# A change to a kernel

A Trainium2 kernel in raw Bass for eight cores. Each change is traced through the code before it is run; then its result is given, and at the end why.

## The inputs

From the reference program:

~~~python
kernel_name = 'mk_seq_preln_d1_jaxref_1024_51de8e'
def setup_inputs(seed: int = 0):
    np.random.seed(seed)
    _w = jnp.asarray
    def _L0_attn_setup():
        import jax, jax.numpy as jnp
        import numpy as np
        B, T, D = (1, 2048, 1024)
        H = 16
        HD = D // H
        WINDOW = 128
        NEG = -10000000000.0
        def _mask(t):
            i = jnp.arange(t)[:, None]
            j = jnp.arange(t)[None, :]
            return ((j <= i) & (j >= i - WINDOW)).astype(jnp.float32)
        def _genetic_fitness(g):
            t = g.shape[2]
            dot = jnp.einsum('bhid,bhjd->bhij', g, g)
            nrm = jnp.linalg.norm(g, axis=-1)
            corr = dot / (nrm[..., :, None] * nrm[..., None, :] + 1e-08)
            corr = jnp.nan_to_num(corr, nan=0.0, posinf=1.0, neginf=-1.0)
            m = _mask(t)[None, None]
            corr = corr * m
            corr = (corr + 1.0) / 2.0
            gene_means = jnp.mean(corr, axis=3)
            denom = gene_means + 0.5
            sum_inv = jnp.sum(1.0 / denom, axis=2, keepdims=True)
            gene_fitness = 1.0 / (denom * sum_inv)
            weighted = corr * gene_fitness[..., None]
            masked = weighted * m + (1.0 - m) * NEG
            return jax.nn.softmax(masked, axis=-1)
        key = jax.random.key(seed)
        ks = jax.random.split(key, 7)
        s = 1.0 / np.sqrt(D)
        return {'x': jax.random.normal(ks[0], (B, T, D), jnp.float32), 'Wg': jax.random.normal(ks[1], (D, D), jnp.float32) * s, 'bg': jax.random.normal(ks[2], (D,), jnp.float32) * 0.01, 'Wv': jax.random.normal(ks[3], (D, D), jnp.float32) * s, 'bv': jax.random.normal(ks[4], (D,), jnp.float32) * 0.01, 'Wo': jax.random.normal(ks[5], (D, D), jnp.float32) * s, 'bo': jax.random.normal(ks[6], (D,), jnp.float32) * 0.01}
    _L0_attn_in = _L0_attn_setup()
    def _L0_ffn_setup():
        import jax, jax.numpy as jnp
        import numpy as np
        import math
        BETA = 0.9
        THRESHOLD = 1.0
        NUM_STEPS = 5
        ALPHA = 2.0
        @jax.custom_vjp
        def spike_fn(u):
            return (u > 0).astype(u.dtype)
        def _spike_fwd(u):
            return (spike_fn(u), u)
        def _spike_bwd(u, g):
            s = jnp.pi / 2.0 * ALPHA * u
            return (g * (ALPHA / 2.0) / (1.0 + s * s),)
        spike_fn.defvjp(_spike_fwd, _spike_bwd)
        key = jax.random.key(seed)
        k1, k2, k3 = jax.random.split(key, 3)
        n_embd = 1024
        x = jax.random.normal(k1, (4, 2048, n_embd), dtype=jnp.float32)
        W_fc = jax.random.normal(k2, (4 * n_embd, n_embd), dtype=jnp.float32) / math.sqrt(n_embd)
        W_proj = jax.random.normal(k3, (n_embd, 4 * n_embd), dtype=jnp.float32) / math.sqrt(4 * n_embd)
        return {'x': x, 'W_fc': W_fc, 'W_proj': W_proj}
    _L0_ffn_in = _L0_ffn_setup()
    _d = {
        "L0_attn_x": _L0_attn_in["x"],
        "L0_attn_Wg": _L0_attn_in["Wg"],
        "L0_attn_bg": _L0_attn_in["bg"],
        "L0_attn_Wv": _L0_attn_in["Wv"],
        "L0_attn_bv": _L0_attn_in["bv"],
        "L0_attn_Wo": _L0_attn_in["Wo"],
        "L0_attn_bo": _L0_attn_in["bo"],
        "L0_ffn_W_fc": _L0_ffn_in["W_fc"],
        "L0_ffn_W_proj": _L0_ffn_in["W_proj"],
    }
    _x0 = _d["L0_attn_x"]
    _d["L0_attn_x"] = jax.random.normal(jax.random.fold_in(jax.random.key(seed), 1), (8, 2048, 1024), dtype=_x0.dtype)
    del _x0
    return _d
~~~

## The kernel

This version passes the check below. Parts that the changes do not touch are left out, as marked.

~~~python
import contextlib
import numpy as np
import ml_dtypes
import concourse.bass as bass
import concourse.mybir as mybir
F32 = mybir.dt.float32
BF16 = mybir.dt.bfloat16
AF = mybir.ActivationFunctionType
ALU = mybir.AluOpType
AX = mybir.AxisListType.X
T, D, H, HD, FF = 2048, 1024, 16, 64, 4096
NT = T // 128
NC = D // 128
NF = FF // 128
BLK = 12288
NX = 7
ND = 32
BETA, THRESHOLD, NUM_STEPS = 0.9, 1.0, 5
CONST_VALS = [0.0, 1.0, 1e-8, 1e-5]
def spike_count(y):
    one, beta = np.float32(THRESHOLD), np.float32(BETA)
    mem, n = np.float32(0.0), 0
    for _ in range(NUM_STEPS):
        reset = np.float32(1.0) if mem - one > 0 else np.float32(0.0)
        mem = np.float32(np.float32(np.float32(beta * mem) + y) - reset * one)
        n += 1 if mem - one > 0 else 0
    return n
def spike_thresholds():
    found = []
    for k in range(1, NUM_STEPS + 1):
        lo, hi = 0, int(np.float32(4.0).view(np.int32))
        while hi - lo > 1:
            mid = (lo + hi) // 2
            if spike_count(np.int32(mid).view(np.float32)) >= k:
                hi = mid
            else:
                lo = mid
        found.append(float(np.int32(lo).view(np.float32)))
    return found
def build_core():
    nc = bass.Bass("TRN2", target_bir_lowering=False)
    xin = nc.dram_tensor("xin", [T, D], F32, kind="ExternalInput")
    wgT = nc.dram_tensor("wgT", [D, D], F32, kind="ExternalInput")
    wvT = nc.dram_tensor("wvT", [D, D], F32, kind="ExternalInput")
    woT = nc.dram_tensor("woT", [D, D], F32, kind="ExternalInput")
    wfcT = nc.dram_tensor("wfcT", [D, FF], F32, kind="ExternalInput")
    wprojT = nc.dram_tensor("wprojT", [FF, D], F32, kind="ExternalInput")
    bgo = nc.dram_tensor("bgo", [2, D], F32, kind="ExternalInput")
    bvp = nc.dram_tensor("bvp", [128, NC], F32, kind="ExternalInput")
    identb = nc.dram_tensor("identb", [128, 128], BF16, kind="ExternalInput")
    onesf = nc.dram_tensor("onesf", [128, 128], F32, kind="ExternalInput")
    onesb = nc.dram_tensor("onesb", [128, 64], BF16, kind="ExternalInput")
    w64 = nc.dram_tensor("w64", [128, 128], BF16, kind="ExternalInput")
    band = nc.dram_tensor("band", [128, 1024], BF16, kind="ExternalInput")
    constsI = nc.dram_tensor("constsI", [128, 4], F32, kind="ExternalInput")
    out = nc.dram_tensor("out", [T, D], F32, kind="ExternalOutput")
    x2d = nc.dram_tensor("x2d", [T, D], F32)
    xtd = nc.dram_tensor("xtd", [NT, 128, D], BF16)
    es = contextlib.ExitStack()
    def sem(name):
        return es.enter_context(nc.semaphore("sem_" + name))
    KB = 1024
    base = (nc.sbuf_base + 63) // 64 * 64
    def at(name, off, n, dt):
        return nc.alloc_sbuf_tensor_at(name, [128, n], dt, offset=base + off)
    o = 0
    con_sb = at("con_sb", o, 4, F32)
    mv = at("mv", o + 32, 8, F32)
    st6 = [at(f"st6{i}", o + 64 + 64 * i, 12, F32) for i in range(2)]
    rstd = at("rstd", o + 192, 4, F32)
    lnv = at("lnv", o + 224, 4, F32)
# ... lines 72 to 79 left out
    onesb_sb = at("onesb_sb", o + 1088, 64, BF16)
    onesf_sb = at("onesf_sb", o + 1216, 128, F32)
    inv_sb = at("inv_sb", o + 1728, 256, F32)
    bvp_sb = at("bvp_sb", o + 2752, NC, F32)
    band_sb = at("band_sb", o + 2784, 1024, BF16)
    w64_sb = at("w64_sb", 4864, 128, BF16)
    bandm = at("bandm", 5120, 256, BF16)
    lni = at("lni", 5632, 32, F32)
    o = 5760
    bvrep = at("bvrep", o, 1024, BF16)
    bgB = at("bgB", o + 2 * KB, 1024, F32)
    cvec = at("cvec", o + 6 * KB, 1024, F32)
    xnTc = [at(f"xnT{i}", o + 6 * KB + 2 * KB * (i - 2), 1024, BF16) for i in range(2, 4)]
    cvh = at("cvh", o, 1024, BF16)
    frb = [at(f"frb{i}", o + 2 * KB * (i + 1), 512, F32) for i in range(3)]
    o += 10 * KB
    wo_sb = at("wo_sb", o, 8192, BF16)
    wpC = at("wpC", o, 8192, BF16)
    o += 16 * KB
    wg_sb = at("wg_sb", o, 8192, BF16)
    wv_sb = at("wv_sb", o + 16 * KB, 8192, BF16)
    wfcA = at("wfcA", o, 4 * 4096, BF16)
    o += 32 * KB
    R1 = at("R1", o, 4 * BLK, BF16)
    wfcB = at("wfcB", o, 4 * 4096, BF16)
    bo_sb = at("bo_sb", o + 2 * (3 * BLK + 8192 + 2048), 1024, F32)
    xe = [at(f"xe{i}", o + 2 * 3 * BLK + 4 * KB * i, 1024, F32) for i in range(4)]
    g_2 = at("g_2", o + 2 * 2 * BLK, 1024, F32)
    wpA = at("wpA", o + 32 * KB, 8 * 1024, BF16)
# ... lines 109 to 125 left out
    prod = at("prod", w, 1024, F32)
    w += 4 * KB
    gh2 = [at(f"gh2{i}", w + 2 * KB * i, 1024, BF16) for i in range(2)]
    w = o
    e_sb = [at(f"e{i}", w + 2 * KB * i, 1024, BF16) for i in range(4)]
    hB = at("hB", w, 8 * 512, BF16)
    w += 8 * KB
    pvT = [at(f"pvT{i}", w + 4 * KB * i, 2048, BF16) for i in range(2)]
    wpD = at("wpD", w, 4 * 1024, BF16)
    w += 8 * KB
    xr = [at(f"xr{i}", w + 4 * KB * i, 1024, F32) for i in range(2)]
    xT2b = at("xT2b", w, 4096, BF16)
    w += 8 * KB
    x2 = [at(f"x2{i}", w + 4 * KB * i, 1024, F32) for i in range(2)]
    x2r = [at(f"x2r{i}", w + 4 * KB * i, 1024, F32) for i in range(2)]
    w += 8 * KB
    rec = at("rec", w + 2 * KB, 512, F32)
    x2n = at("x2n", w + 4 * KB, 1024, BF16)
    xt2 = [at(f"xt2{i}", w + 6 * KB * i, 1024, BF16) for i in range(2)]
    ob = [at(f"ob{i}", w + 2 * KB * i, 512, F32) for i in range(3)]
    cnt = [at(f"cnt{i}", w + 6 * KB + KB * i, 512, BF16) for i in range(2)]
    w += 8 * KB
    xT2a = at("xT2a", w, 4096, BF16)
    xT2 = [xT2a, xT2b]
    esb = contextlib.ExitStack()
    psT = [esb.enter_context(nc.psum_tensor(f"psT{i}", [128, 1024], BF16)) for i in range(2)]
    esb.close()
    ps = es.enter_context(nc.psum_tensor("ps", [128, 4096], F32))
    def bank(k, n=1):
        return ps[:, 512 * k:512 * (k + n)]
    SB = [6, 2]
    FB = [6, 7, 2, 3]
    YB = [4, 0]
# ... lines 159 to 166 left out
    s_xe = [sem(f"xe{i}") for i in range(4)]
    s_bn, s_mv, s_lv, s_rs, s_xn = sem("bn"), sem("mv"), sem("lv"), sem("rs"), sem("xn")
    s_trx, s_xT = sem("trx"), sem("xT")
    s_G, s_g, s_sq, s_ssq = sem("G"), sem("g"), sem("sq"), sem("ssq")
    s_nm, s_id, s_bs, s_li = sem("nm"), sem("id"), sem("bs"), sem("li")
    s_lq, s_rq, s_gh = sem("lq"), sem("rq"), sem("gh")
    s_W, s_pw, s_ge, s_inv = sem("W"), sem("pw"), sem("ge"), sem("inv")
    s_g2 = sem("g2")
    s_tg = [sem(f"tg{i}") for i in range(3)]
    s_tg2 = [sem(f"tg2{i}") for i in range(2)]
    s_V, s_vev, s_bvr = sem("V"), sem("vev"), sem("bvr")
    s_Vh, s_vh = sem("Vh"), sem("vh")
    s_is, s_sm, s_scl, s_cm, s_cv = sem("is"), sem("sm"), sem("scl"), sem("cm"), sem("cv")
    s_S, s_e, s_m = sem("S"), sem("e"), sem("m")
    s_den, s_PV, s_ln, s_rec, s_pv = sem("den"), sem("PV"), sem("ln"), sem("rec"), sem("pv")
    s_xr = [sem("xr0"), sem("xr1")]
    s_O, s_x2, s_ch = sem("O"), sem("x2"), sem("ch")
    s_x2st = [sem("x2st0"), sem("x2st1")]
    s_mv2, s_bn2, s_lv2, s_rs2, s_x2n = (sem("mv2"), sem("bn2"), sem("lv2"), sem("rs2"),
                                         sem("x2n"))
    s_t2, s_xt2 = sem("t2"), sem("xt2")
    s_xst = [sem("xst0"), sem("xst1")]
    s_xT2 = {b: sem(f"xT2{b}") for b in range(1, 4)}
    s_F, s_r, s_h = sem("F"), sem("r"), sem("h")
    s_pj, s_y, s_c, s_o = sem("pj"), sem("y"), sem("c"), sem("o")
    s_x2r = [sem("x2r0"), sem("x2r1")]
    s_out = [sem(f"out{i}") for i in range(3)]
    for i, v in enumerate(CONST_VALS):
        nc.const_aps.register(F32, v, con_sb[:, i:i + 1])
    CST = [(onesb_sb, onesb), (bvp_sb, bvp), (w64_sb, w64)]
    N_CST = 16 * (1 + len(CST))
    TH = spike_thresholds()
    def gT(t, c, r0, n=1):
        a = BLK * (t // 4) + 512 * c + 128 * (t % 4)
        return R1[r0:r0 + 64, a:a + 128 * n]
    def g2T(t, c, r0, n=1):
        a = BLK * (t // 4) + 4096 + 512 * c + 128 * (t % 4)
        return R1[r0:r0 + 64, a:a + 128 * n]
    def turned(t, second):
        a = BLK * (t // 4) + (4096 if second else 0)
        return R1[:, a:a + 4096].rearrange("p (c q) -> p c q", c=NC)[
            :, :, 128 * (t % 4):128 * (t % 4) + 128]
    def vtile(t):
        a = BLK * (t // 4) + 8192 + 1024 * (t % 4)
        return R1[:, a:a + 1024]
    def by_head(tensor, off, row):
        return bass.AP(tensor, off, [[row, 128], [1, H], [0, HD]])
    def heads(ap):
        return ap.rearrange("p (h d) -> p h d", h=H)
    def wfc(k, f):
        src, kk = (wfcA, k) if k < 4 else (wfcB, k - 4)
        return src[:, 4096 * kk + 128 * f:4096 * kk + 128 * f + 128]
    def wproj(f, nh):
        for src, f0, f1 in ((wpA, 0, 8), (wpB, 8, 20), (wpC, 20, 28), (wpD, 28, 32)):
            if f0 <= f < f1:
                return src[:, 1024 * (f - f0) + 512 * nh:1024 * (f - f0) + 512 * nh + 512]
    def hid(f):
        return hA[:, 512 * f:512 * f + 512] if f < 24 else hB[:, 512 * (f - 24):512 * (f - 23)]
    def scores(u):
        ap = bank(SB[u % 2], 2).rearrange("p (a k) -> p a k", a=2)
        return ap[:, :, 128:512] if u < 8 else ap
    def shares(tensor, u):
        ap = tensor[:].rearrange("p (a k) -> p a k", a=2)
        return ap[:, :, 128:512] if u < 8 else ap
    def x_tile(t):
        return xe[t - 2] if 2 <= t < 6 else xa[t % 2]
    def wait_x(engine, t):
        if 2 <= t < 6:
            engine.wait_ge(s_xe[t - 2], 16)
        else:
            engine.wait_ge(s_x[t % 2], 16 * (t // 2 + 1 if t < 2 else t // 2 - 1))
    def gene_bank(t, nh):
        return {(1, 0): 1, (1, 1): 4, (2, 1): 5}.get((t, nh), 2 + nh)
    def gene_count(t, nh):
        return t + 1 + 3 * nh if t < 3 else 2 * t + nh + 1
    def gene_tile(t):
        return g_2 if t == 2 else g_sb[t % 2]
    V_ORDER = [(v, 0) for v in range(4)] + [(v, 1) for v in range(4)] + \
        [(v, nh) for v in range(4, NT - 3) for nh in range(2)]
    V_BEHIND = [0, 0, 0, 2, 3, 2, 2, 2, 2, 2, 2, 2, 2, 1, 1, 1]
    V_UNTIL = [sum(V_BEHIND[:t + 1]) for t in range(NT)]
    def values_at(t):
        return range(V_UNTIL[t] - V_BEHIND[t], V_UNTIL[t])
    def v_done(v):
        return V_ORDER.index((v, 1)) + 1
    def value_bank(i):
        return 4 + i % 2
    def wait_turned(engine, t, second):
        if second:
            engine.wait_ge(s_tg2[t % 2], 16 * (t // 2 + 1))
        else:
            engine.wait_ge(s_tg[t % 3], 16 * (t // 3 + 1))
    NB = 2 * (NT - 1) + 9 + 1
    def o_chunk(d):
        return d - 5 if 0 <= d - 5 < 2 * NT else None
    def x2_chunk(d):
        return d - 6 if 0 <= d - 6 < 2 * NT else None
    def at_step(d, first):
        return (d - first) // 2 if d >= first and (d - first) % 2 == 0 and \
            (d - first) // 2 < NT else None
    def early_f(d):
        return [2 * (d - ND), 2 * (d - ND) + 1] if d >= ND else []
    N_EARLY = 2 * (NB - ND)
    def unit_genes(engine, t):
        engine.wait_ge(s_rq, t + 1)
        if t >= 2:
            engine.wait_ge(s_gh, t)
        if t >= 3:
            engine.wait_ge(s_W, 2 * (t - 1))
            engine.wait_ge(s_g2, t - 2)
            wait_turned(engine, t - 3, False)
        engine.tensor_tensor(heads(ghat[t % 3][:]), heads(gene_tile(t)[:]),
                             by_head(rq, 16 * (t % 2), 32), ALU.mult).then_inc(s_gh, 1)
    def sync_program(sp):
        sp.dma_start(out=xa[0][:], in_=xin[0:128, :]).then_inc(s_x[0], 16)
        sp.dma_start(out=con_sb[:], in_=constsI[:]).then_inc(s_con, 16)
        sp.dma_start(out=ident_sb[:], in_=identb[:]).then_inc(s_id, 16)
        sp.dma_start(out=bgB[0:1, :], in_=bgo[0:1, :]).then_inc(s_bg, 16)
        sp.dma_start(out=onesf_sb[:], in_=onesf[:]).then_inc(s_bg, 16)
        sp.dma_start(out=xa[1][:], in_=xin[128:256, :]).then_inc(s_x[1], 16)
        sp.dma_start(out=xe[0][:], in_=xin[256:384, :]).then_inc(s_xe[0], 16)
        sp.dma_start(out=band_sb[:, 0:256], in_=band[:, 0:256]).then_inc(s_bd, 16)
        def load_x(t):
            sp.wait_ge(s_xn, t - 1)
            sp.dma_start(out=x_tile(t)[:], in_=xin[128 * t:128 * (t + 1), :]
                         ).then_inc(s_xe[t - 2] if t < 6 else s_x[t % 2], 16)
# ... lines 293 to 296 left out
        for t in range(2, NT + 2):
# ... lines 298 to 308 left out
            if 2 <= t <= NT + 1:
                q = t - 2
                sp.wait_ge(s_gh, q + 1)
                sp.dma_start_transpose(out=turned(q, False), in_=ghat[q % 3][:]
                                       ).then_inc(s_tg[q % 3], 16)
# ... lines 314 to 319 left out
        sp.dma_start_transpose(out=turned(NT - 1, True), in_=gh2[(NT - 1) % 2][:]
                               ).then_inc(s_tg2[(NT - 1) % 2], 16)
        def load_xr(tt):
            if tt >= 2:
                sp.wait_ge(s_x2, 2 * tt - 2)
            sp.dma_start(out=xr[tt % 2][:], in_=xin[128 * tt:128 * (tt + 1), :]
                         ).then_inc(s_xr[tt % 2], 16)
        def load_xT2(b):
            for i in range(2):
                sp.wait_ge(s_xst[i], 16 * 2 * b)
            if b >= 2:
                sp.wait_ge(s_F, NF * (b - 1))
            sp.dma_start(out=xT2[b % 2][:].rearrange("p (t k) -> p t k", t=4),
                         in_=xtd[4 * b:4 * b + 4, :, :].rearrange("t p k -> p t k")
                         ).then_inc(s_xT2[b], 16)
        def load_x2r(tt):
            if tt >= 2:
                sp.wait_ge(s_o, 2 * tt - 2)
            sp.wait_ge(s_x2st[tt % 2], 16 * (tt // 2 + 1))
            sp.dma_start(out=x2r[tt % 2][:], in_=x2d[128 * tt:128 * (tt + 1), :]
                         ).then_inc(s_x2r[tt % 2], 16)
        def store_xt(tt):
            sp.wait_ge(s_xt2, tt + 1)
            sp.dma_start(out=xtd[tt, :, :], in_=xt2[tt % 2][:]).then_inc(s_xst[tt % 2], 16)
        sp.wait_ge(s_V, 2 * NT - 4)
        sp.wait_ge(s_inv, NT)
        for t in range(NT - 3, NT):
            wait_turned(sp, t, False)
        for t in range(NT - 2, NT):
            wait_turned(sp, t, True)
        load_xr(0)
        load_xr(1)
        for tt in range(NT):
            sp.wait_ge(s_x2, 2 * tt + 2)
            if tt + 2 < NT:
                load_xr(tt + 2)
            sp.dma_start(out=x2d[128 * tt:128 * (tt + 1), :], in_=x2[tt % 2][:]
                         ).then_inc(s_x2st[tt % 2], 16)
            if tt - 1 >= 4:
                store_xt(tt - 1)
        store_xt(NT - 1)
        load_xT2(1)
        sp.wait_ge(s_x2n, NT)
        for i in range(2):
            sp.wait_ge(s_x2st[i], 16 * NT // 2)
        load_x2r(0)
        load_x2r(1)
        for tt in range(NT):
            if tt % 4 == 0 and tt // 4 + 2 < 4:
                load_xT2(tt // 4 + 2)
            for nh in range(2):
                n = 2 * tt + nh
                sp.wait_ge(s_o, n + 1)
                sp.dma_start(out=out[128 * tt:128 * (tt + 1), 512 * nh:512 * nh + 512],
                             in_=ob[n % 3][:]).then_inc(s_out[n % 3], 16)
            if tt + 2 < NT:
                load_x2r(tt + 2)
        for i in range(3):
            sp.wait_ge(s_out[i], 16 * len(range(i, 2 * NT, 3)))
    def gpsimd_program(gp):
        def load_cols(dst, src, nh, s):
            gp.dma_start(out=dst[:].rearrange("p (c d) -> p c d", c=NC)[:, :, 512 * nh:512 * nh + 512],
                         in_=src[:].rearrange("(c p) d -> p c d", p=128)[:, :, 512 * nh:512 * nh + 512]
                         ).then_inc(s, 16)
        for nh in range(2):
            load_cols(wg_sb, wgT, nh, s_wg[nh])
        gp.wait_ge(s_wg[1], 16)
        load_cols(wv_sb, wvT, 0, s_wv[0])
        gp.wait_ge(s_bd, 16)
        wait_x(gp, 3)
        wait_x(gp, 4)
        load_cols(wv_sb, wvT, 1, s_wv[1])
        def load_wfc(k):
            dst = wfcA[:, 4096 * k:4096 * (k + 1)] if k < 4 else wfcB[:, 4096 * (k - 4):4096 * (k - 3)]
            gp.dma_start(out=dst, in_=wfcT[128 * k:128 * (k + 1), :]).then_inc(s_wfc, 16)
        for t in range(NT):
            if t == NT - 1:
                gp.wait_ge(s_G, 2 * NT)
                load_wfc(0)
                load_wfc(1)
            if 5 <= t < 13:
                c = t - 5
                gp.dma_start(out=wo_sb[:, 1024 * c:1024 * c + 1024],
                             in_=woT[128 * c:128 * c + 128, :]).then_inc(s_wo, 16)
            if t == 0:
                unit_genes(gp, 2)
            elif 2 <= t < NT - 2:
                unit_genes(gp, t + 1)
            gp.wait_ge(s_inv, t + 1)
            gp.wait_ge(s_gh, t + 1)
            if t >= 2:
                wait_turned(gp, t - 2, True)
            gp.tensor_tensor(heads(gh2[t % 2][:]), heads(ghat[t % 3][:]),
                             by_head(inv_sb, H * t, 256), ALU.mult).then_inc(s_g2, 1)
        gp.wait_ge(s_PV, 4)
        gp.wait_ge(s_Vh, 4)
        load_wfc(2)
        gp.wait_ge(s_PV, 8)
        load_wfc(3)
        gp.wait_ge(s_PV, 12)
        load_wfc(4)
        gp.wait_ge(s_PV, 15)
        load_wfc(5)
        gp.wait_ge(s_PV, 18)
        load_wfc(6)
        gp.wait_ge(s_PV, 21)
        load_wfc(7)
        def load_wproj(dst, f0, f1, s):
            gp.dma_start(out=dst[:].rearrange("p (j d) -> p j d", d=1024),
                         in_=wprojT[128 * f0:128 * f1, :].rearrange("(j p) d -> p j d", p=128)
                         ).then_inc(s, 16)
        gp.wait_ge(s_PV, 28)
        load_wproj(wpA, 0, 8, s_wp[0])
        load_wproj(wpB, 8, 20, s_wp[1])
        gp.wait_ge(s_O, 2 * NT)
        load_wproj(wpC, 20, 28, s_wp[2])
        load_wproj(wpD, 28, 32, s_wp[3])
    def tensor_program(te):
        def turn(dst, src):
            for c in range(NC):
                mm = te.transpose(dst[:, 128 * c:128 * c + 128], src[:, 128 * c:128 * c + 128],
                                  ident_sb[:])
            return mm
        def turn_x(t):
            te.wait_ge(s_xn, t + 1)
            if t > 0:
                te.wait_ge(s_xT, t)
            turn(psT[0], xn[t % 2]).then_inc(s_trx, 1)
        def value_half(v, nh, at_bank):
            for k in range(NC):
                mm = te.matmul(bank(at_bank), xnT[v % NX][:, 128 * k:128 * k + 128],
                               wv_sb[:, 1024 * k + 512 * nh:1024 * k + 512 * nh + 512],
                               start=(k == 0), stop=(k == NC - 1))
            return mm
        def values(i):
            v, nh = V_ORDER[i]
            if v == 0:
                te.wait_ge(s_wv[nh], 16)
            if i < 2:
                te.wait_ge(s_g, gene_count(i + 1, 1))
            if i >= 2:
                te.wait_ge(s_vev, i - 1)
            value_half(v, nh, value_bank(i)).then_inc(s_V, 1)
        def last_values(v, nh):
            if v == NT - 3 and nh == 0:
                te.wait_ge(s_cv, 2)
            elif v == NT - 2:
                te.wait_ge(s_vev, 2 * NT - 5 + nh)
            elif v == NT - 1:
                te.wait_ge(s_vh, nh + 1)
            value_half(v, nh, nh).then_inc(s_Vh if v >= NT - 2 else s_V, 1)
        def genes(t, nh):
            if nh == 0:
                te.wait_ge(s_xT, t + 1)
            if t == 0:
                te.wait_ge(s_wg[nh], 16)
            elif t < 3 and nh == 1:
                te.wait_ge(s_bb, 1)
            elif t == 2:
                te.wait_ge(s_g, gene_count(0, 0))
            elif t == 3:
                te.wait_ge(s_g, (gene_count(2, 0), gene_count(0, 1))[nh])
            elif t > 3:
                te.wait_ge(s_g, gene_count(t - 1, nh))
            for k in range(NC):
                mm = te.matmul(bank(gene_bank(t, nh)), xnT[t % NX][:, 128 * k:128 * k + 128],
                               wg_sb[:, 1024 * k + 512 * nh:1024 * k + 512 * nh + 512],
                               start=(k == 0), stop=(k == NC - 1))
            mm.then_inc(s_G, 1)
        def window(q):
            te.wait_ge(s_gh, q + 1)
            if q == 0:
                te.wait_ge(s_bs, 1)
            for nh in range(2):
                if q > 0:
                    te.wait_ge(s_pw, 2 * q - 1 + nh)
                    te.matmul(bank(6 + nh), bandm[:, 0:128],
                              ghat[(q - 1) % 3][:, 512 * nh:512 * nh + 512],
                              start=True, stop=False)
                te.matmul(bank(6 + nh), bandm[:, 128:256],
                          ghat[q % 3][:, 512 * nh:512 * nh + 512],
                          start=(q == 0), stop=True).then_inc(s_W, 1)
        te.wait_ge(s_id, 16)
        turn_x(0)
        te.wait_ge(s_bg, 32)
        for nh in range(2):
            mm = te.matmul(bank(4 + nh), onesf_sb[0:1, :], bgB[0:1, 512 * nh:512 * nh + 512],
                           start=True, stop=True)
        mm.then_inc(s_bm, 1)
        def constant_row(nh):
            if nh == 0:
                te.wait_ge(s_xT, NT)
                te.wait_ge(s_bvr, 1)
                te.wait_ge(s_wo, 16 * NC)
            for c in range(NC):
                mm = te.matmul(bank(nh), bvrep[:, 128 * c:128 * c + 128],
                               wo_sb[:, 1024 * c + 512 * nh:1024 * c + 512 * nh + 512],
                               start=(c == 0), stop=(c == NC - 1))
            mm.then_inc(s_cm, 1)
        turn_x(1)
        genes(0, 0)
        turn_x(2)
        genes(1, 0)
        genes(2, 0)
        genes(0, 1)
        genes(1, 1)
        turn_x(3)
        genes(2, 1)
        genes(3, 0)
        genes(3, 1)
        window(0)
        window(1)
        values(0)
        turn_x(4)
        values(1)
        genes(4, 0)
        genes(4, 1)
        window(2)
        values(2)
        values(3)
        turn_x(5)
        values(4)
        genes(5, 0)
        genes(5, 1)
        window(3)
        turn_x(6)
        for i in values_at(5):
            values(i)
        window(4)
        for t in range(6, NT):
            genes(t, 0)
            genes(t, 1)
            if t + 1 < NT:
                turn_x(t + 1)
            window(t - 1)
            for i in values_at(t):
                values(i)
        constant_row(0)
        constant_row(1)
        window(NT - 1)
        values(2 * (NT - 4))
        values(2 * (NT - 4) + 1)
        te.wait_ge(s_inv, NT)
        te.matmul(ps[:, 512 * 6:512 * 6 + 256], onesf_sb[:], inv_sb[:],
                  start=True, stop=True).then_inc(s_is, 1)
        last_values(NT - 3, 0)
        def score(u):
# ... lines 567 to 580 left out
            if qa > 0:
                for a in range(2):
                    te.matmul(bank(b0 + a)[:, 0:128], gT(qa - 1, p, 64 * a), g2T(qa, p, 64 * a),
                              start=True, stop=True)
            for a in range(2):
                te.matmul(bank(b0 + a)[:, 128:384], gT(qa, p, 64 * a), g2T(qa, p, 64 * a, 2),
                          start=True, stop=True)
            for a in range(2):
                mm = te.matmul(bank(b0 + a)[:, 384:512], gT(qa + 1, p, 64 * a),
                               g2T(qa + 1, p, 64 * a), start=True, stop=True)
            mm.then_inc(s_S, 1)
# ... lines 592 to 597 left out
                def lhs(t, a):
                    if what == "ones":
                        return onesb_sb[:]
                    return vtile(t)[:, 128 * p + 64 * a:128 * p + 64 * a + 64]
# ... lines 602 to 615 left out
        def first_matrix(F):
# ... lines 617 to 628 left out
            for k in range(NC):
                if b == 0:
                    rhs = xT2a[:, 512 * k:512 * k + 512]
                else:
                    rhs = xT2[b % 2][:].rearrange("p (t k q) -> p t k q", t=4, k=NC)[:, :, k, :]
                mm = te.matmul(bank(FB[F % 4]), wfc(k, f), rhs, start=(k == 0),
                               stop=(k == NC - 1))
            mm.then_inc(s_F, 1)
        def second_matrix(b):
            for tti in range(4):
# ... lines 639 to 651 left out
                for f, nh in order:
                    if tti == 0 and nh == 0:
                        te.wait_ge(s_h, NF * b + f + 1)
                    if tt == 0 and nh == 0 and f in (0, 8, 20, 28):
                        te.wait_ge(s_wp[(0, 8, 20, 28).index(f)], 16)
                    mm = te.matmul(bank(y0 + nh), hid(f)[:, 128 * tti:128 * tti + 128],
                                   wproj(f, nh), start=(f == 0), stop=(f == NF - 1))
                    if f == NF - 1:
# ... lines 660 to 663 left out
        for d in range(NB):
            oc = o_chunk(d)
            if oc is not None:
# ... lines 667 to 674 left out
                if nh == 1 and tt >= 2:
                    te.wait_ge(s_xt2, tt - 1)
                te.matmul(bank(nh), w64_sb[:], cvh[:, 512 * nh:512 * nh + 512], start=True,
                          stop=False)
                for c in range(NC):
                    mm = te.matmul(bank(nh),
                                   pvT[g % 2][:, 256 * c + 128 * (tt % 2):256 * c + 128 * (tt % 2) + 128],
                                   wo_sb[:, 1024 * c + 512 * nh:1024 * c + 512 * nh + 512],
# ... lines 683 to 687 left out
            if tt is not None:
                te.wait_ge(s_x2n, tt + 1)
                te.wait_ge(s_x2, min(2 * NT, 2 * tt + 4))
                turn(psT[1], x2n).then_inc(s_t2, 1)
            if d < ND:
                if 2 * d + 3 < 2 * ND:
# ... lines 694 to 701 left out
                if d == 1:
                    te.wait_ge(s_vev, 2 * NT - 4)
                weigh(d, "ones", bank(5), s_den)
                if d > 0:
                    te.wait_ge(s_pv, d)
                weigh(d, "v", bank(4), s_PV)
            for f in early_f(d):
                first_matrix(f)
# ... lines 710 to 714 left out
    def vector_program(ve):
        def stats(t):
            src = x_tile(t)
            wait_x(ve, t)
            if t >= 2:
                ve.wait_ge(s_mv, t - 1)
            for i in range(2):
                ve.bn_stats(st6[t % 2][:, 6 * i:6 * i + 6], src[:, 512 * i:512 * i + 512]
                            ).then_inc(s_bn, 1)
            ve.wait_ge(s_bn, 2 * t + 2)
            ve.bn_aggr(mv[:, 2 * (t % 4):2 * (t % 4) + 2], st6[t % 2][:]).then_inc(s_mv, 1)
        def shift(t):
            m = mv[:, 2 * (t % 4):2 * (t % 4) + 1]
            ve.wait_ge(s_rs, t + 1)
            ve.scalar_tensor_tensor(m, m, -1.0, rstd[:, t % 4:t % 4 + 1], ALU.mult, ALU.mult
                                    ).then_inc(s_nm, 1)
        stats(0)
        shift(0)
        stats(1)
        shift(1)
        def added(t, nh):
            ve.wait_ge(s_G, gene_count(t, nh))
            if t > 2:
                ve.wait_ge(s_sq, t - 1)
                ve.wait_ge(s_gh, t - 1)
            ve.tensor_tensor(gene_tile(t)[:, 512 * nh:512 * nh + 512], bank(gene_bank(t, nh)),
                             bgB[:, 512 * nh:512 * nh + 512], ALU.add).then_inc(s_g, 1)
        def lengths(t):
            ve.wait_ge(s_sq, t + 1)
            ve.tensor_reduce(ssq[:, 16 * (t % 2):16 * (t % 2) + 16], heads(gsq[:]), AX, ALU.add
                             ).then_inc(s_ssq, 1)
        def products(q):
            for nh in range(2):
                ve.wait_ge(s_W, 2 * q + nh + 1)
                ve.wait_ge(s_ge, q)
                ve.tensor_tensor(prod[:, 512 * nh:512 * nh + 512], bank(6 + nh),
                                 ghat[q % 3][:, 512 * nh:512 * nh + 512], ALU.mult
                                 ).then_inc(s_pw, 1)
        def summed(q):
            ve.wait_ge(s_pw, 2 * q + 2)
            if q >= 2:
                ve.wait_ge(s_inv, q - 1)
            ve.tensor_reduce(gene[:, 16 * (q % 2):16 * (q % 2) + 16], heads(prod[:]), AX, ALU.add
                             ).then_inc(s_ge, 1)
        stats(2)
        shift(2)
        ve.wait_ge(s_bb, 1)
        added(0, 0)
        added(1, 0)
        stats(3)
        added(2, 0)
        shift(3)
        added(0, 1)
        ve.wait_ge(s_bd, 16)
        ve.tensor_scalar(bandm[:], band_sb[:, 0:256], 1.0 / (2 * T), None, ALU.mult
                         ).then_inc(s_bs, 1)
        added(1, 1)
        lengths(0)
        added(2, 1)
        unit_genes(ve, 0)
        lengths(1)
        stats(4)
        unit_genes(ve, 1)
        shift(4)
        added(3, 0)
        added(3, 1)
        lengths(2)
        products(0)
        summed(0)
        products(1)
        summed(1)
        stats(5)
        lengths(3)
        shift(5)
        added(4, 0)
        added(4, 1)
        products(2)
        summed(2)
        for t in range(4, NT + 1):
            if t + 2 < NT:
                stats(t + 2)
            if 4 < t < NT:
                added(t, 0)
                added(t, 1)
            if t + 2 < NT:
                shift(t + 2)
            if t == 4:
                lengths(t)
            products(t - 1)
            if 4 < t < NT:
                lengths(t)
            if t != NT - 1:
                summed(t - 1)
            if t == NT - 1:
                unit_genes(ve, t)
                summed(t - 1)
            if t == NT - 5:
# ... lines 812 to 816 left out
        for nh in range(2):
            ve.wait_ge(s_cm, nh + 1)
            if nh == 0:
                ve.wait_ge(s_V, v_done(NT - 5))
            ve.tensor_tensor(cvec[:, 512 * nh:512 * nh + 512], bank(nh),
                             bo_sb[:, 512 * nh:512 * nh + 512], ALU.add).then_inc(s_cv, 1)
        ve.wait_ge(s_is, 1)
# ... lines 824 to 833 left out
        def scaled(u):
            g, p = u // 8, u % 8
            if g % 2 == 0 and u < 2 * ND:
                if p == 0:
                    for t in range(2 * g, 2 * g + 4):
                        wait_turned(ve, t, False)
                a = BLK * (g // 2) + 512 * p
                ve.tensor_scalar(R1[:, a:a + 512], R1[:, a:a + 512], scale2[:, p:p + 1], None,
                                 ALU.mult).then_inc(s_scl, 1)
        for u in range(4):
            scaled(u)
        def masked(u):
            ve.wait_ge(s_e, u + 1)
            e = shares(e_sb[u % 4], u)
            ve.tensor_tensor(e, e, shares(band_sb, u), ALU.mult).then_inc(s_m, 1)
        def squared(F):
            b, f = F // NF, F % NF
            ve.wait_ge(s_r, F + 1)
            if f == 0 and b > 0:
                ve.wait_ge(s_pj, 8 * b)
            ve.tensor_tensor(hid(f), frb[F % 3][:], frb[F % 3][:], ALU.mult).then_inc(s_h, 1)
        for d in range(NB):
            if d < ND:
                masked(2 * d)
                masked(2 * d + 1)
                scaled(2 * d + 4)
                scaled(2 * d + 5)
            oc = x2_chunk(d)
            if oc is not None:
                tt, nh = oc // 2, oc % 2
                ve.wait_ge(s_O, oc + 1)
                ve.wait_ge(s_xr[tt % 2], 16 * (tt // 2 + 1))
                if tt >= 2:
                    ve.wait_ge(s_x2st[tt % 2], 16 * (tt // 2))
                ve.tensor_tensor(x2[tt % 2][:, 512 * nh:512 * nh + 512], bank(nh),
                                 xr[tt % 2][:, 512 * nh:512 * nh + 512], ALU.add).then_inc(s_x2, 1)
            for f in early_f(d - 1):
                squared(f)
            if 0 < d <= ND:
                q = d - 1
                g = q // 4
                if q == 0:
                    ve.wait_ge(s_V, 2 * NT - 4)
                elif q == 4:
                    ve.wait_ge(s_Vh, 4)
                ve.wait_ge(s_rec, q + 1)
                ve.wait_ge(s_PV, q + 1)
                if g >= 2 and q % 4 == 0:
                    ve.wait_ge(s_O, 4 * (g - 1))
                ve.tensor_tensor(pvT[g % 2][:, 512 * (q % 4):512 * (q % 4) + 512], bank(4), rec[:],
                                 ALU.mult).then_inc(s_pv, 1)
            if 1 <= d <= 4:
# ... lines 886 to 888 left out
                ve.tensor_copy(vtile(NT - 2 + n // 2)[:, 512 * (n % 2):512 * (n % 2) + 512],
                               bank(n % 2)).then_inc(s_vh, 1)
            if d == 2:
                ve.tensor_copy(cvh[:], cvec[:]).then_inc(s_ch, 1)
            if d == 3:
                ve.wait_ge(s_ch, 1)
                ve.tensor_tensor(cvh[64:128, :], cvec[64:128, :], cvh[64:128, :], ALU.subtract
                                 ).then_inc(s_ch, 1)
            tt = at_step(d, 7)
            if tt is not None:
                ve.wait_ge(s_x2, 2 * tt + 2)
                if tt >= 2:
                    ve.wait_ge(s_mv2, tt - 1)
                else:
                    ve.wait_ge(s_mv, NT)
                for i in range(2):
                    ve.bn_stats(st6[tt % 2][:, 6 * i:6 * i + 6], x2[tt % 2][:, 512 * i:512 * i + 512]
                                ).then_inc(s_bn2, 1)
                ve.wait_ge(s_bn2, 2 * tt + 2)
                ve.bn_aggr(mv[:, 2 * (tt % 4):2 * (tt % 4) + 2], st6[tt % 2][:]).then_inc(s_mv2, 1)
            tt = at_step(d, 8)
            if tt is not None:
                ve.wait_ge(s_rs2, tt + 1)
                if tt > 0:
                    ve.wait_ge(s_t2, tt)
                ve.tensor_scalar(x2n[:], x2[tt % 2][:], mv[:, 2 * (tt % 4):2 * (tt % 4) + 1],
                                 rstd[:, tt % 4:tt % 4 + 1], ALU.subtract, ALU.mult
                                 ).then_inc(s_x2n, 1)
        def spikes(tt, nh):
            n = 2 * tt + nh
            y = bank(YB[tt % 2] + nh)
            ve.wait_ge(s_pj, n + 1)
            ve.tensor_scalar(cnt[n % 2][:], y, TH[0], None, ALU.is_gt).then_inc(s_c, 1)
            for k in range(1, NUM_STEPS):
                ve.wait_ge(s_c, 4 * n + k)
                if k == 1 and n > 0:
                    ve.wait_ge(s_o, n)
                op = ve.scalar_tensor_tensor(cnt[(n + k) % 2][:], y, TH[k], cnt[(n + k - 1) % 2][:],
                                             ALU.is_gt, ALU.add)
                op.then_inc(s_c if k < NUM_STEPS - 1 else s_y, 1)
            ve.wait_ge(s_y, n + 1)
            ve.wait_ge(s_x2r[tt % 2], 16 * (tt // 2 + 1))
            if n >= 3:
                ve.wait_ge(s_out[n % 3], 16 * (n // 3))
            ve.scalar_tensor_tensor(ob[n % 3][:], cnt[(n + NUM_STEPS - 1) % 2][:], 1.0 / NUM_STEPS,
                                    x2r[tt % 2][:, 512 * nh:512 * nh + 512], ALU.mult, ALU.add
                                    ).then_inc(s_o, 1)
# ... lines 936 to 948 left out
    def scalar_program(sc):
        sc.wait_ge(s_con, 16)
        def rstd_of(t, s_in, s_mid, s_done):
            sc.wait_ge(s_in, t + 1)
            sc.activation(lnv[:, t % 4:t % 4 + 1], mv[:, 2 * (t % 4) + 1:2 * (t % 4) + 2], AF.Ln,
                          bias=1e-5).then_inc(s_mid, 1)
            sc.wait_ge(s_mid, t + 1)
            sc.activation(rstd[:, t % 4:t % 4 + 1], lnv[:, t % 4:t % 4 + 1], AF.Exp, scale=-0.5
                          ).then_inc(s_done, 1)
        def out_x(t):
            sc.wait_ge(s_trx, t + 1)
            if t >= NX:
                sc.wait_ge(s_V, v_done(t - NX))
            sc.activation(xnT[t % NX][:], psT[0][:], AF.Identity).then_inc(s_xT, 1)
        def out_v(i):
            v, nh = V_ORDER[i]
            sc.wait_ge(s_V, i + 1)
            sc.activation(vtile(v)[:, 512 * nh:512 * nh + 512], bank(value_bank(i)),
                          AF.Identity).then_inc(s_vev, 1)
        def normed(t):
            sc.wait_ge(s_nm, t + 1)
            if t >= 2:
                sc.wait_ge(s_trx, t - 1)
            sc.activation(xn[t % 2][:], x_tile(t)[:], AF.Identity,
                          bias=mv[:, 2 * (t % 4):2 * (t % 4) + 1], scale=rstd[:, t % 4:t % 4 + 1]
                          ).then_inc(s_xn, 1)
        rstd_of(0, s_mv, s_lv, s_rs)
        normed(0)
        out_x(0)
        rstd_of(1, s_mv, s_lv, s_rs)
        normed(1)
        sc.wait_ge(s_bm, 1)
        sc.activation(bgB[:], bank(4, 2), AF.Identity).then_inc(s_bb, 1)
        def unit(t):
            sc.wait_ge(s_ssq, t + 1)
            sc.activation(lnq[:], ssq[:, 16 * (t % 2):16 * (t % 2) + 16], AF.Ln, bias=1e-8
                          ).then_inc(s_lq, 1)
            sc.wait_ge(s_lq, t + 1)
            sc.activation(rq[:, 16 * (t % 2):16 * (t % 2) + 16], lnq[:], AF.Exp, scale=-0.5
                          ).then_inc(s_rq, 1)
        def inverse(q):
            ln = lni[:, 16 * (q % 2):16 * (q % 2) + 16]
            sc.wait_ge(s_ge, q + 1)
            sc.activation(ln, gene[:, 16 * (q % 2):16 * (q % 2) + 16], AF.Ln, bias=1.0
                          ).then_inc(s_li, 1)
            sc.wait_ge(s_li, q + 1)
            sc.activation(inv_sb[:, H * q:H * (q + 1)], ln, AF.Exp, scale=-1.0
                          ).then_inc(s_inv, 1)
        def squares(t):
            sc.wait_ge(s_g, gene_count(t, 1))
            if t > 0:
                sc.wait_ge(s_ssq, t)
            sc.activation(gsq[:], gene_tile(t)[:], AF.Square).then_inc(s_sq, 1)
        out_x(1)
        rstd_of(2, s_mv, s_lv, s_rs)
        normed(2)
        out_x(2)
        rstd_of(3, s_mv, s_lv, s_rs)
        normed(3)
        squares(0)
        out_x(3)
        unit(0)
        squares(1)
        unit(1)
        squares(2)
        rstd_of(4, s_mv, s_lv, s_rs)
        normed(4)
        unit(2)
        out_x(4)
        out_v(0)
        squares(3)
        out_v(1)
        inverse(0)
        inverse(1)
        rstd_of(5, s_mv, s_lv, s_rs)
        normed(5)
        unit(3)
        out_v(2)
        squares(4)
        out_v(3)
        out_x(5)
        inverse(2)
        rstd_of(6, s_mv, s_lv, s_rs)
        normed(6)
        out_v(4)
        unit(4)
        inverse(3)
        for t in range(5, NT):
            if t + 2 < NT:
                rstd_of(t + 2, s_mv, s_lv, s_rs)
            if t + 1 < NT:
                out_x(t + 1)
            squares(t)
            if t + 2 < NT:
                normed(t + 2)
            unit(t)
            inverse(t - 1)
            for i in values_at(t):
                out_v(i)
        inverse(NT - 1)
        out_v(2 * (NT - 4))
        out_v(2 * (NT - 4) + 1)
        def last_v(nh):
            sc.wait_ge(s_V, 2 * (NT - 3) + nh + 1)
            sc.activation(vtile(NT - 3)[:, 512 * nh:512 * nh + 512], bank(nh), AF.Identity
                          ).then_inc(s_vev, 1)
        def exps(u):
            sc.wait_ge(s_S, u + 1)
            if u == 0:
                sc.wait_ge(s_xn, NT)
            if u >= 4:
                sc.wait_ge(s_PV, u // 2 - 1)
            sc.activation(shares(e_sb[u % 4], u), scores(u), AF.Exp).then_inc(s_e, 1)
        def relu(F):
            sc.wait_ge(s_F, F + 1)
            if F >= 3:
                sc.wait_ge(s_h, F - 2)
            sc.activation(frb[F % 3][:], bank(FB[F % 4]), AF.Relu).then_inc(s_r, 1)
        def out_t(tt):
            sc.wait_ge(s_t2, tt + 1)
            if tt < 4:
                dst = xT2a[:].rearrange("p (c q) -> p c q", c=NC)[:, :, 128 * tt:128 * tt + 128]
                sc.activation(dst, psT[1][:].rearrange("p (c q) -> p c q", c=NC), AF.Identity
                              ).then_inc(s_xt2, 1)
            else:
                if tt >= 6:
                    sc.wait_ge(s_xst[tt % 2], 16 * ((tt - 4) // 2))
                sc.activation(xt2[tt % 2][:], psT[1][:], AF.Identity).then_inc(s_xt2, 1)
        for d in range(NB):
            if d < ND:
# ... lines 1079 to 1085 left out
            if 0 < d <= ND:
# ... lines 1087 to 1090 left out
                else:
# ... lines 1092 to 1094 left out
                    sc.wait_ge(s_g2, NT)
                sc.activation(rec[:], bank(5), AF.Ln).then_inc(s_ln, 1)
                sc.wait_ge(s_ln, q + 1)
                sc.activation(rec[:], rec[:], AF.Exp, scale=-1.0).then_inc(s_rec, 1)
            tt = at_step(d, 8)
            if tt is not None:
                rstd_of(tt, s_mv2, s_lv2, s_rs2)
            if d >= ND - 1 and at_step(d, 9) is not None:
                out_t(at_step(d, 9))
            for f in early_f(d):
                relu(f)
        for F in range(N_EARLY, 4 * NF):
# ... lines 1107 to 1114 left out
def prep_inputs(xb, Wg, bg, Wv, bv, Wo, bo, W_fc, W_proj):
# ... lines 1116 to 1120 left out
    return {
# ... lines 1122 to 1133 left out
        "band": np.tile(band, (1, 4)).astype(bf),
        "constsI": np.tile(np.array([CONST_VALS], dtype=f32), (128, 1)),
    }
from concourse.bass_utils import run_bass_kernel_spmd
def kernel(L0_attn_x, L0_attn_Wg, L0_attn_bg, L0_attn_Wv, L0_attn_bv,
# ... lines 1139 to 1145 left out
    for c in range(8):
        m = dict(base)
        m["xin"] = x[c]
        in_maps.append(m)
    nc = build_core()
    res = run_bass_kernel_spmd(nc, in_maps, core_ids=list(range(8)))
# ... lines 1152 to 1154 left out
~~~

## The check

Each version is built for the chip and then run in the instruction-level simulator with its race detector on. The run must end, and the outputs must be finite and agree with the reference within bounds. A version can fail by a data race, a semaphore race, a deadlock, NaN or inf, wrong values, a read of memory that it has not written, or a refusal by the build. The simulator fills memory that was never written with NaN and refuses most reads of bytes that still belong to an earlier tile.

## Change 1, to the kernel above

~~~diff
--- before.py
+++ after.py
@@ -91,6 +91,7 @@
     cvec = at("cvec", o + 6 * KB, 1024, F32)
     xnTc = [at(f"xnT{i}", o + 6 * KB + 2 * KB * (i - 2), 1024, BF16) for i in range(2, 4)]
     cvh = at("cvh", o, 1024, BF16)
+    x2c = at("x2c", o + 2 * KB, 1024, F32)
     frb = [at(f"frb{i}", o + 2 * KB * (i + 1), 512, F32) for i in range(3)]
     o += 10 * KB
     wo_sb = at("wo_sb", o, 8192, BF16)
@@ -137,6 +138,7 @@
     xT2b = at("xT2b", w, 4096, BF16)
     w += 8 * KB
     x2 = [at(f"x2{i}", w + 4 * KB * i, 1024, F32) for i in range(2)]
+    x2.append(x2c)
     x2r = [at(f"x2r{i}", w + 4 * KB * i, 1024, F32) for i in range(2)]
     w += 8 * KB
     rec = at("rec", w + 2 * KB, 512, F32)
@@ -181,7 +183,7 @@
     s_den, s_PV, s_ln, s_rec, s_pv = sem("den"), sem("PV"), sem("ln"), sem("rec"), sem("pv")
     s_xr = [sem("xr0"), sem("xr1")]
     s_O, s_x2, s_ch = sem("O"), sem("x2"), sem("ch")
-    s_x2st = [sem("x2st0"), sem("x2st1")]
+    s_x2st = [sem(f"x2st{i}") for i in range(3)]
     s_mv2, s_bn2, s_lv2, s_rs2, s_x2n = (sem("mv2"), sem("bn2"), sem("lv2"), sem("rs2"),
                                          sem("x2n"))
     s_t2, s_xt2 = sem("t2"), sem("xt2")
@@ -256,6 +258,9 @@
             engine.wait_ge(s_tg2[t % 2], 16 * (t // 2 + 1))
         else:
             engine.wait_ge(s_tg[t % 3], 16 * (t // 3 + 1))
+    X2_AT = [tt % 3 for tt in range(12)] + [0, 1, 0, 1]
+    def x2_stores(tt):
+        return 16 * X2_AT[:tt + 1].count(X2_AT[tt])
     NB = 2 * (NT - 1) + 9 + 1
     def o_chunk(d):
         return d - 5 if 0 <= d - 5 < 2 * NT else None
@@ -269,7 +274,7 @@
     N_EARLY = 2 * (NB - ND)
     def unit_genes(engine, t):
         engine.wait_ge(s_rq, t + 1)
-        if t >= 2:
+        if t > 0:
             engine.wait_ge(s_gh, t)
         if t >= 3:
             engine.wait_ge(s_W, 2 * (t - 1))
@@ -335,7 +340,7 @@
         def load_x2r(tt):
             if tt >= 2:
                 sp.wait_ge(s_o, 2 * tt - 2)
-            sp.wait_ge(s_x2st[tt % 2], 16 * (tt // 2 + 1))
+            sp.wait_ge(s_x2st[X2_AT[tt]], x2_stores(tt))
             sp.dma_start(out=x2r[tt % 2][:], in_=x2d[128 * tt:128 * (tt + 1), :]
                          ).then_inc(s_x2r[tt % 2], 16)
         def store_xt(tt):
@@ -353,15 +358,15 @@
             sp.wait_ge(s_x2, 2 * tt + 2)
             if tt + 2 < NT:
                 load_xr(tt + 2)
-            sp.dma_start(out=x2d[128 * tt:128 * (tt + 1), :], in_=x2[tt % 2][:]
-                         ).then_inc(s_x2st[tt % 2], 16)
+            sp.dma_start(out=x2d[128 * tt:128 * (tt + 1), :], in_=x2[X2_AT[tt]][:]
+                         ).then_inc(s_x2st[X2_AT[tt]], 16)
             if tt - 1 >= 4:
                 store_xt(tt - 1)
         store_xt(NT - 1)
         load_xT2(1)
         sp.wait_ge(s_x2n, NT)
-        for i in range(2):
-            sp.wait_ge(s_x2st[i], 16 * NT // 2)
+        for tt in range(11, NT):
+            sp.wait_ge(s_x2st[X2_AT[tt]], x2_stores(tt))
         load_x2r(0)
         load_x2r(1)
         for tt in range(NT):
@@ -402,7 +407,8 @@
                 gp.dma_start(out=wo_sb[:, 1024 * c:1024 * c + 1024],
                              in_=woT[128 * c:128 * c + 128, :]).then_inc(s_wo, 16)
             if t == 0:
-                unit_genes(gp, 2)
+                for first in range(3):
+                    unit_genes(gp, first)
             elif 2 <= t < NT - 2:
                 unit_genes(gp, t + 1)
             gp.wait_ge(s_inv, t + 1)
@@ -526,15 +532,15 @@
         turn_x(3)
         genes(2, 1)
         genes(3, 0)
+        window(0)
         genes(3, 1)
-        window(0)
+        turn_x(4)
         window(1)
         values(0)
-        turn_x(4)
-        values(1)
         genes(4, 0)
         genes(4, 1)
         window(2)
+        values(1)
         values(2)
         values(3)
         turn_x(5)
@@ -741,6 +747,8 @@
                              bgB[:, 512 * nh:512 * nh + 512], ALU.add).then_inc(s_g, 1)
         def lengths(t):
             ve.wait_ge(s_sq, t + 1)
+            if t >= 2:
+                ve.wait_ge(s_rq, t - 1)
             ve.tensor_reduce(ssq[:, 16 * (t % 2):16 * (t % 2) + 16], heads(gsq[:]), AX, ALU.add
                              ).then_inc(s_ssq, 1)
         def products(q):
@@ -771,20 +779,18 @@
         added(1, 1)
         lengths(0)
         added(2, 1)
-        unit_genes(ve, 0)
         lengths(1)
         stats(4)
-        unit_genes(ve, 1)
+        lengths(2)
         shift(4)
+        products(0)
         added(3, 0)
         added(3, 1)
-        lengths(2)
-        products(0)
         summed(0)
         products(1)
+        lengths(3)
+        stats(5)
         summed(1)
-        stats(5)
-        lengths(3)
         shift(5)
         added(4, 0)
         added(4, 1)
@@ -863,9 +869,9 @@
                 tt, nh = oc // 2, oc % 2
                 ve.wait_ge(s_O, oc + 1)
                 ve.wait_ge(s_xr[tt % 2], 16 * (tt // 2 + 1))
-                if tt >= 2:
-                    ve.wait_ge(s_x2st[tt % 2], 16 * (tt // 2))
-                ve.tensor_tensor(x2[tt % 2][:, 512 * nh:512 * nh + 512], bank(nh),
+                if tt >= 3:
+                    ve.wait_ge(s_x2st[X2_AT[tt]], x2_stores(tt) - 16)
+                ve.tensor_tensor(x2[X2_AT[tt]][:, 512 * nh:512 * nh + 512], bank(nh),
                                  xr[tt % 2][:, 512 * nh:512 * nh + 512], ALU.add).then_inc(s_x2, 1)
             for f in early_f(d - 1):
                 squared(f)
@@ -902,7 +908,7 @@
                 else:
                     ve.wait_ge(s_mv, NT)
                 for i in range(2):
-                    ve.bn_stats(st6[tt % 2][:, 6 * i:6 * i + 6], x2[tt % 2][:, 512 * i:512 * i + 512]
+                    ve.bn_stats(st6[tt % 2][:, 6 * i:6 * i + 6], x2[X2_AT[tt]][:, 512 * i:512 * i + 512]
                                 ).then_inc(s_bn2, 1)
                 ve.wait_ge(s_bn2, 2 * tt + 2)
                 ve.bn_aggr(mv[:, 2 * (tt % 4):2 * (tt % 4) + 2], st6[tt % 2][:]).then_inc(s_mv2, 1)
@@ -911,7 +917,7 @@
                 ve.wait_ge(s_rs2, tt + 1)
                 if tt > 0:
                     ve.wait_ge(s_t2, tt)
-                ve.tensor_scalar(x2n[:], x2[tt % 2][:], mv[:, 2 * (tt % 4):2 * (tt % 4) + 1],
+                ve.tensor_scalar(x2n[:], x2[X2_AT[tt]][:], mv[:, 2 * (tt % 4):2 * (tt % 4) + 1],
                                  rstd[:, tt % 4:tt % 4 + 1], ALU.subtract, ALU.mult
                                  ).then_inc(s_x2n, 1)
         def spikes(tt, nh):
@@ -981,6 +987,8 @@
         sc.activation(bgB[:], bank(4, 2), AF.Identity).then_inc(s_bb, 1)
         def unit(t):
             sc.wait_ge(s_ssq, t + 1)
+            if t >= 2:
+                sc.wait_ge(s_gh, t - 1)
             sc.activation(lnq[:], ssq[:, 16 * (t % 2):16 * (t % 2) + 16], AF.Ln, bias=1e-8
                           ).then_inc(s_lq, 1)
             sc.wait_ge(s_lq, t + 1)
@@ -1012,19 +1020,19 @@
         unit(1)
         squares(2)
         rstd_of(4, s_mv, s_lv, s_rs)
+        unit(2)
         normed(4)
-        unit(2)
         out_x(4)
+        squares(3)
         out_v(0)
-        squares(3)
+        inverse(0)
+        unit(3)
+        rstd_of(5, s_mv, s_lv, s_rs)
+        inverse(1)
+        normed(5)
         out_v(1)
-        inverse(0)
-        inverse(1)
-        rstd_of(5, s_mv, s_lv, s_rs)
-        normed(5)
-        unit(3)
+        squares(4)
         out_v(2)
-        squares(4)
         out_v(3)
         out_x(5)
         inverse(2)
@@ -1061,6 +1069,8 @@
             sc.activation(shares(e_sb[u % 4], u), scores(u), AF.Exp).then_inc(s_e, 1)
         def relu(F):
             sc.wait_ge(s_F, F + 1)
+            if F == 0:
+                sc.wait_ge(s_x2st[2], x2_stores(11))
             if F >= 3:
                 sc.wait_ge(s_h, F - 2)
             sc.activation(frb[F % 3][:], bank(FB[F % 4]), AF.Relu).then_inc(s_r, 1)
~~~

### Trace

1. Hunks in order.
 - New `x2c` at `o + 2 KB`, 4 KB. `x2` grows to three buffers and `s_x2st` to three semaphores.
 - `X2_AT` and `x2_stores` are added. `unit_genes` waits on `s_gh` from t = 1.
 - `load_x2r`, the x2d store and the wait before the reloads use the new slots.
 - gpsimd runs `unit_genes` 0, 1, 2 at its t = 0; vector loses 0 and 1.
 - Tensor: window(0) moves before genes(3,1), turn_x(4) before window(1), values(1) after window(2).
 - `lengths` gains `s_rq >= t-1`. The vector head is reordered.
 - x2 writes, `bn_stats` and x2n reads use `X2_AT`.
 - `unit` gains `s_gh >= t-1`. The scalar head is reordered.
 - `relu(0)` waits on `s_x2st[2]`.

2. Bytes of x2c. With o = 5760, x2c covers o+2K to o+6K. That is exactly `bgB` (4 KB) and also `frb[0]` and `frb[1]`. `cvh`/`bvrep` end at o+2K; `cvec`, `frb[2]` and xnTc begin at o+6K. So only bgB and two frb buffers matter.
 - bgB: the last reader is `added(15, 1)` on vector. The first x2c write is tile 2, chunk 4, at d = 10 on vector, after the NB loop has begun and after many semaphore waits that follow those adds. The PE read of bgB row 0 precedes `s_bm`.
 - No space is added.

3. Can relu overwrite x2c while tile 11 is in use? `X2_AT` = 0,1,2 four times, then 0,1,0,1. Slot 2 holds tiles 2, 5, 8, 11, so `x2_stores(11)` = 64, the final value of that semaphore.
 - `relu(0)` runs at d = 32, since `early_f` starts at ND = 32, and it waits for 64. That closes the DMA read.
 - The vector reads remain: x2n of tile 11 is at d = 8 + 22 = 30. Scalar at d = 31 calls `out_t(11)`, as `at_step(31, 9)` = 11. It waits `s_t2 >= 12`, and PE raised that after `s_x2n >= 12`. So relu(0) follows the last vector read.
 - relu(1), on frb[1], is behind relu(0) in scalar's strict FIFO.

4. Can that relu wait hang? Sync issues store 11 at iteration 11 before `store_xt(10)`. It needs `s_x2 >= 24`, which is chunk 23 at vector d = 29, and `store_xt(9)` from the previous iteration. The call site of tile 9's out_t, before d = 31, is in left-out lines. No printed line places any of these behind relu(0).

5. Slot reuse.
 - Tile 3 waits slot 0 at 32−16 = 16; tile 12 waits 64; tile 14 waits 80; tile 15 waits 80 on slot 1. Each is the store immediately preceding in that slot.
 - Vector reads: tile 12's x2n is at d = 32, and tile 14's first write is at d = 34. Two apart still suffices.
 - A later store increments only after vector has passed the earlier threshold, so no two stores share a count in flight.
 - The wait before the reloads covers tiles 11 to 15: 64, 80, 80, 96, 96. `x2r` overlays slots 0 and 1, and `s_x2n >= NT` plus these waits cover it.

6. Is every tile normalised once? gpsimd does 0, 1, 2, then t+1 for t = 2..13, giving 3..14; vector does 15. `s_gh` rises in order: each waits for t, and vector's last waits for 15. Operands are SBUF, the same kind as tile 2's, so legal for gpsimd.
 - `ghat[0]` is rewritten at t = 3 after `s_W >= 4`. Window(1) waited `s_pw` 1 and 2, so products(0) has finished reading.

7. Removed vector order: `added(3)` writes `g_sb[1]`, now read by gpsimd at tile 1. The line `ve.wait_ge(s_gh, t - 1)` gives 2. Squares(1) is covered by `s_sq >= 2`. For tile 4, `s_gh >= 3` covers g_sb[0].
 - `rq` half t%2: unit(2) overwrites the half that tile 0 reads. The new `s_gh >= 1` closes it; unit(3) uses 2. `ssq`: lengths(2) waits `s_rq >= 1`, so unit(0) has read its half.

8. Head deadlock hunt, following the four queues.
 - unit_genes(0) needs `s_rq` 1: squares(0) needs `s_g` 4, then out_x(3) needs turn_x(3), which is before window(0). Good.
 - PE window(0) needs `s_gh` 1 and `s_bs`, both upstream. Vector stats(4), lengths(2), shift(4) need rstd_of(4), which precedes unit(2) on scalar. unit(2) needs `s_ssq` 3 from lengths(2), and `s_gh` 1.
 - normed(4) needs shift(4), issued before products(0). turn_x(4) then needs `s_xn` 5, and genes(3,1) is already done. products(0) needs only window(0).
 - added(3) needs G 7 and 8. squares(3) needs `s_g` 8. Window(1) needs `s_pw` 2 and `s_gh` 2.
 - out_v(0) needs values(0), then inverse(0) needs summed(0). unit(3) needs lengths(3), after products(1).
 - rstd_of(5) needs stats(5). inverse(1) needs summed(1). normed(5) needs shift(5). The two queues agree in order.

9. Continue through the head. out_v(1) needs values(1) after window(2): `s_gh` 3, `s_pw` 4, genes(4) with `s_g` 8. None needs out_v(1). values(2) needs vev 1, values(3) needs vev 2. squares(4) needs added(4), which needs shift(5) and `s_gh` 3.
 - Then out_x(5), inverse(2), rstd_of(6), normed(6), out_v(4), unit(4) with lengths(4), and inverse(3). The last needs window(3), hence unit_genes(3): `s_g2 >= 1`, and gpsimd first passes `s_inv >= 2`, supplied by inverse(1) before out_v(1).
 - In the loop at t = 5, unit(5)'s `s_gh >= 4` is already implied by added(5). At t = 15 lengths waits `s_rq >= 14`.

10. PSUM: window(0) first uses banks 6 and 7; genes(3,1) is bank 3, after `s_g` 4; turn_x(4) is bank 0, after `s_xT` 4; values(1) is bank 5, after `s_g` 6. The waits travelled with the moved calls.
 - `mv` slot 1 for stats(5): load_x(5) waits `s_xn >= 4`, so normed(1) is done.

11. One dependency is partly hidden: gpsimd passes `wait_x(gp, 4)` before unit_genes(0), and Sync waits for `s_gh >= 1` in its first transpose trip. Would load_x(4) be issued behind that? Its place in sync_program is left out. normed(2), which it needs, has no gene dependency, so a load placed ahead of the transpose closes; a load placed behind it would hang. The printed lines do not establish such a cycle.

12. Weighing: the riskiest new access is x2c under frb[0] and frb[1]. It is closed by `sc.wait_ge(s_x2st[2], x2_stores(11))` together with out_t(11)'s `s_t2` wait. The `rq` reuse under the moved normalisation is closed by the new `s_gh` wait in `unit`. The remaining doubt is Sync's hidden load order. The forecast is that the version passes.

Verdict before the run: it passes the check (chance of passing: 83 in 100).

### Result

The version passed the check. It also gave the right result on a Trainium2 chip.

## Why change 1 passed

A near version failed with a data race:

~~~text
RaceCondition: Single-core race (core 0)
WRITE(rq_51) without proper synchronization with prior op READ(rq_51) which is Pool instruction #9, but this WRITE is only synchronized with Pool instructions through #4.
Prior Instruction I-476 :  PL TensorTensor out=[dt.bfloat16@ghat0_103_set:[[1024, 128], [1, 1024]]] in=[dt.float32@g0_100_set:[[1024, 128], [1, 1024]], dt.float32@rq_51_set:[[32, 128], [1, 16], [0, 64]]] op=AluOpType.mult  update:S[sem_gh]++1
Current Instruction I-7521 : ACT Activation out=[dt.float32@rq_51_set:[[32, 128], [1, 16]]] in=[dt.float32@lnq_52_set:[[16, 128], [1, 16]], 0, -0.5, 0] func=ActivationFunctionType.Exp  update:S[sem_rq]++1
~~~

From that version to this one:

~~~diff
--- before.py
+++ after.py
@@ -748,4 +748,6 @@
         def lengths(t):
             ve.wait_ge(s_sq, t + 1)
+            if t >= 2:
+                ve.wait_ge(s_rq, t - 1)
             ve.tensor_reduce(ssq[:, 16 * (t % 2):16 * (t % 2) + 16], heads(gsq[:]), AX, ALU.add
                              ).then_inc(s_ssq, 1)
@@ -986,4 +988,6 @@
         def unit(t):
             sc.wait_ge(s_ssq, t + 1)
+            if t >= 2:
+                sc.wait_ge(s_gh, t - 1)
             sc.activation(lnq[:], ssq[:, 16 * (t % 2):16 * (t % 2) + 16], AF.Ln, bias=1e-8
                           ).then_inc(s_lq, 1)
~~~

The weakest place is `rq`. `unit(t)` writes half `t % 2` with its Exp, and `unit_genes(t - 2)` still reads that half. In the passing kernel, vector ran `unit_genes(ve, 0)` and `unit_genes(ve, 1)` ahead of `lengths(2)`, so `sc.wait_ge(s_ssq, t + 1)` in `unit(2)` and `unit(3)` came after both reads. The change gives those two calls to gpsimd, and `s_ssq >= 3` in `unit(2)` then says nothing about `unit_genes(gp, 0)`. `added(3)`, which waits for `s_gh`, now stands behind `lengths(2)` and cannot help `unit(2)`.

The added `sc.wait_ge(s_gh, t - 1)` under `if t >= 2:` restores the order: 1 for `unit(2)`, 2 for `unit(3)`. From tile 3 on, `added(t)` already waits for `s_gh >= t - 1` before `squares(t)`, so only the wait in `unit(2)` adds an order that was missing.

The near version lacked that wait. Its message names I-476, a Pool multiply reading `g0` and `rq` into `ghat0`, hence `unit_genes(gp, 0)`, and I-7521, an ACT Exp writing `rq`. No tile is printed for that Exp, but it is `unit(2)`'s: of the later writers of tile 0's half, only `unit(2)` does not stand behind an `added` that waits for `s_gh`. The write was synchronized with Pool only through #4, and the read is #9. The deciding rule comes from the message: a write needs a synchronized order after an earlier read by another engine.

The trace in hindsight. Step 7 decided it: "The new `s_gh >= 1` closes it; unit(3) uses 2" names the very wait whose absence made the near version race.

Step 8 has one false phrase: "Vector stats(4), lengths(2), shift(4) need rstd_of(4)". Only `shift(4)` waits for `s_rs` (at 5); `rstd_of(4)` itself waits for `stats(4)` through `s_mv >= 5`, and `lengths(2)` waits for `s_sq` and `s_rq`. The conclusion of that step stands.

Steps 4 and 11 rested partly on left-out lines: the `out_t` call before step 31 and the place of `load_x(4)`. The passing run shows that neither hangs.

To carry over. When work that reads a double-buffered tile moves to another engine, check what ordered the next writer of that half; if it was the old engine's queue order, the writer needs a new order after the new reader, such as a wait on the new reader's semaphore, unless a wait that it already stands behind (here `added(3)`'s for `unit(3)`) gives it.
